# A change to a kernel

A Trainium2 kernel in raw Bass. Each change is traced through the code before it is run; then its result is given, and at the end why.

## The inputs

From the reference program:

~~~python
kernel_name = 'mk_vit_tower_d1_tok_img512_r4_301ed6'
~~~

The reference program's inputs, by name, type and shape:

~~~text
x: float32 [128, 2, 104, 104]
L0_tok_gamma: float32 [10, 104, 104]
L0_tok_beta: float32 [10, 104, 104]
L0_tok_W: float32 [128, 10, 8, 8]
L0_tok_b: float32 [128]
L0_attn_Wq: float32 [128, 128]
L0_attn_Wv: float32 [128, 128]
L0_attn_Wk: float32 [128, 128]
L0_ffn_Ws: float32 [128, 8]
L0_ffn_bs: float32 [8]
L0_ffn_W1: float32 [8, 128, 512]
L0_ffn_b1: float32 [8, 512]
L0_ffn_W2: float32 [8, 512, 128]
L0_ffn_b2: float32 [8, 128]
~~~

## The kernel

This version passes the check below. Parts that the changes do not touch are left out, as marked.

~~~python
from contextlib import ExitStack
import numpy as np
import concourse.bass as bass
from concourse import mybir
F32 = mybir.dt.float32
BF16 = mybir.dt.bfloat16
F16 = mybir.dt.float16
I32 = mybir.dt.int32
ALU = mybir.AluOpType
ACT = mybir.ActivationFunctionType
AX = mybir.AxisListType
IMAGES = 128
# ... lines 13 to 27 left out
TRIPLES = -(-IMAGES // 3)
# ... lines 29 to 105 left out
        self.psum = nc.alloc_psum_tensor("bank", [128, 8, 512], F32)
# ... lines 107 to 121 left out
def tokens(nc, kept, hnT, a):
    with ExitStack() as ctx:
# ... lines 124 to 176 left out
        s_set, s_idb = sem("constants_set"), sem("ident_cast")
# ... lines 178 to 210 left out
        with nc.Block() as block:
# ... lines 212 to 269 left out
            def _(act):
# ... lines 271 to 304 left out
                def write_hnT(q):
# ... lines 306 to 311 left out
                    def images(i, first, count, image, of_three):
                        return bass.AP(tensor=turned.tensor, offset=turned.offset + D * i + image,
                                       ap=[step, [D, count], [3, TRIPLES if of_three == 2 else TRIPLES - 1], [1, of_three]])
                    def pair_columns(at, stride, count):
                        first = groups[:, at:at + 1, :]
                        return bass.AP(tensor=first.tensor, offset=first.offset,
                                       ap=[first.ap[0], [1, count], [TRIPLE, TRIPLES], [stride, 2]])
# ... lines 319 to 324 left out
                    nc.scalar.activation(groups[:, X_H0 + t:X_H0 + t + n, 0:TRIPLES - 1].unsqueeze(3), images(0, t, n, 2, 1),
# ... lines 326 to 620 left out
def attention(nc, kept, hnT, ffn, plan, experts, a):
    with ExitStack() as ctx:
        def sb(name, shape, dt=F32):
            return ctx.enter_context(nc.sbuf_tensor("attn_" + name, shape, dt))
        def sem(name):
            return nc.alloc_semaphore("attn_" + name)
        HINS = 3
        KEYS = HEAD + 1
        TAILS = 3 * TAIL
        N = [TAILS, HEAD, HEAD, HEAD]
        ROWS = [TAILS, 128, 128, 128]
        X_AT = [X_T0, X_H1, X_H2, X_H0]
        E_T, E_1 = 0, TAILS
        E_0 = E_1 + HEAD
        E_0T, E_Z0 = E_0 + HEAD, E_0 + TOKENS
        E_1T = BANK
        E_Z1 = E_1T + TAIL
        E_2T = E_Z1 + 2 * TAIL
        E_2 = E_2T + TAIL
        E_COLS = E_2 + HEAD
        TAIL_COLUMNS = [E_0T, E_1T - TAIL, E_Z1]
        O_AT = 5 * BANK - (D + 1)
        upper_bf = sb("upper_bf", [128, 128], BF16)
        ones_bf = sb("ones_bf", [128, 128], BF16)
        tri_bf = sb("tri_bf", [128, 2, 128], BF16)
        w_s0 = sb("w_s_centred", [128, EXPERTS])
        d_mean = sb("one_128th", [128, 128])
        p_hi, p_lo = (sb(n, [128, 3, D], F16) for n in ("projection_hi", "projection_lo"))
        x_hi, x_lo = (sb(n, [128, 2, TRIPLE], F16) for n in ("x_hi", "x_lo"))
        tqk = sb("tanh_qk", [128, 2, TRIPLE])
        qk_hi, qk_lo = (sb(n, [128, 2, TRIPLE], F16) for n in ("qk_hi", "qk_lo"))
        v1 = sb("tanh_v_and_twos", [128, TILES, D + 1])
        e = sb("exp_scores", [128, E_COLS])
        hin = sb("h_in", [128, HINS, TILES, D])
        den = sb("denominators", [128, TILES])
        pay = sb("payload", [128, RING, TILES, PAY])
        bn6 = sb("bn_stats2", [128, 2, BATCH, TILES, 6])
        ve, root, term = (sb(n, [128, BATCH, TILES]) for n in ("var_eps2", "rstd2", "newton_term"))
        hT = sb("h_transposed", [128, 2, TILES * D])
        lb = sb("logits", [128, BATCH, TILES, EXPERTS])
        d = sb("logits_less_max", [128, BATCH, TILES, EXPERTS])
        w, m, m2 = (sb("tie_order", [128, BATCH, TILES, EXPERTS]), sb("max_logit", [128, BATCH, TILES]),
                    sb("first_max", [128, BATCH, TILES]))
        oh = sb("one_hot", [128, BATCH * TILES + 1, EXPERTS], BF16)
        ex = lb
        se = sb("sum_exp", [128, 2, BATCH, TILES])
        rr, pos = sb("ranks", [128, BATCH * TILES, EXPERTS]), sb("position", [128, BATCH * TILES])
        idx = sb("row_index", [128, 4, BATCH * TILES], I32)
        W_RING = 3
        w_ffn = sb("w_ffn_f32", [128, W_RING, EXPERTS * D])
        b2 = w_ffn[0:96, 0:3, :]
        b2_mid = w_ffn[0:96, 0, 0:EXPERTS * D // 2].bitcast(BF16)
        TR = TILES * EXPERTS
        flat_psum = kept.psum[:, :, :].rearrange("p b c -> p (b c)")
        qk_ps = kept.psum[:, 0:2, 0:TRIPLE]
        v_ps, t_ps = kept.banks[2], kept.banks[6]
        s_ps = flat_psum[:, 3 * BANK:3 * BANK + E_COLS]
        o_ps = flat_psum[:, O_AT:O_AT + TILES * (D + 1)]
        o = o_ps.rearrange("p (k e) -> p k e", e=D + 1)
        lg_ps, rk_ps = kept.banks[7][:, 0:BATCH * TR], kept.banks[7][:, BATCH * TR:BATCH * TR + (BATCH * TILES + 1) * EXPERTS]
        s_init, s_qkps, s_tqk, s_qk = sem("a_init"), sem("qk_ps"), sem("tanh_qk"), sem("qk_lo")
        s_qkhi = sem("qk_hi")
        s_phi, s_plo, s_xhi, s_xlo = sem("projection_hi"), sem("projection_lo"), sem("x_hi"), sem("x_lo")
        s_vps, s_v = sem("v_ps"), sem("tanh_v")
        s_sps, s_e, s_ops = sem("scores_ps"), sem("exp_scores"), sem("o_ps")
        s_hin = [sem(f"h_in{i}") for i in range(HINS)]
        s_tail, s_h2, s_bn = sem("h2_tails"), sem("h2"), sem("bn2")
        s_root, s_rs = sem("newton_step"), sem("rstd2")
        s_tps, s_hT, s_lg, s_lb = sem("hT_ps"), sem("hT"), sem("logits_ps"), sem("logits_read")
        s_choice, s_place, s_placed = sem("choice_step"), sem("place_step"), sem("placed")
        s_ex, s_rk, s_rk_read = sem("exp_logits"), sem("ranks_ps"), sem("ranks_read")
        s_b2, s_b2_step = sem("b2_loaded"), sem("b2_step")
        s_den, s_w_hi, s_w_lo = sem("denominators"), sem("w_hi"), sem("w_lo")
        s_cs, s_ws0 = sem("w_s_means"), sem("w_s_centred")
        s_w = [sem(f"w_part_loaded{i}") for i in range(W_RING)]
        s_sc = [sem(f"scattered{i}") for i in range(4)]
        INIT_V, INIT_SCORES, INITS = 1, 8, 18
        CHOICE, PLACE = 6, 5
        NEWTON = 3
        MOMENTS = 3
        ROOT = MOMENTS + 1 + 3 * NEWTON
# ... lines 702 to 708 stand in the diff
            return BATCHES[b][1]
        def batch_ending(n):
            ends = [b for b, (first, count) in enumerate(BATCHES) if first + count - 1 == n]
            return ends[0] if ends else None
        def batch_of(p):
            return next(b for b, (first, count) in enumerate(BATCHES) if first <= p < first + count)
        RING_AT, before = [], {}
        last_in = [None] * RING
        for first, count in BATCHES:
            at = 0 if not RING_AT else RING_AT[-1] + BATCHES[len(RING_AT) - 1][1]
            at = 0 if at + count > RING else at
            RING_AT.append(at)
            for p in range(first, first + count):
                before[p] = last_in[at + p - first]
                last_in[at + p - first] = p
        def slot(p):
            b = batch_of(p)
            return RING_AT[b] + p - BATCHES[b][0]
        def rows_of(p, k):
            return 0 if p == TRIPLES - 1 and k == 3 else ROWS[k]
        def scattered(b):
            return 16 * sum(rows_of(p, k) > 0 for c in range(b % 4, b + 1, 4)
                            for p in range(BATCHES[c][0], sum(BATCHES[c])) for k in range(TILES))
        def loads_of(p):
            return 4 if p < TRIPLES - 1 else 3
        def w_part(n):
            i, at = divmod(n - W_FIRST, W_EVERY)
            if at or not 0 <= i < 2 * FC:
                return None
            names, c = ("w2_hi", "w2_lo") if i >= FC else ("w1_hi", "w1_lo"), i % FC
            return w_ffn[:, i % W_RING, :], ffn[names[0]][c][:, :], ffn[names[1]][c][:, :], i
        with nc.Block() as block:
            @block.sync
            def _(sp):
                def load(p):
                    r, h, images = p % HINS, kept.h, min(3, IMAGES - 3 * p)
                    if p >= HINS:
                        sp.wait_ge(s_h2, p - HINS + 1)
                    sp.dma_start(hin[:, r, 1:1 + images, :], h[3 * p:3 * p + images, 0:128 * D]
                                 .rearrange("b (t e) -> t b e", e=D)).then_inc(s_hin[r], 16)
                    for k, image in ((1, 0), (2, 1), (0, 2)):
                        if image < images:
                            sp.dma_start(hin[TAIL * k:TAIL * (k + 1), r, 0, :], h[3 * p + image:3 * p + image + 1, HEAD * D:]
                                         .rearrange("b (t e) -> (b t) e", e=D)).then_inc(s_hin[r], 16)
                def load_w(i):
                    if i < W_RING:
                        sp.wait_ge(s_b2_step, 7)
                    else:
                        sp.wait_ge(s_w_lo, i - W_RING + 1)
                    src, c = a["w2" if i >= FC else "w1"], i % FC
                    sp.dma_start(w_ffn[:, i % W_RING, :], src[:, c * EXPERTS * D:(c + 1) * EXPERTS * D])\
                        .then_inc(s_w[i % W_RING], 16)
                for p in range(TRIPLES):
                    load(p)
                    if p == 0:
                        sp.dma_start(b2[:, 0, :], a["b2"].broadcast_to([96, EXPERTS * D])).then_inc(s_b2, 16)
                    if p == W_FIRST:
                        for i in range(W_RING):
                            load_w(i)
                    i, at = divmod(p - W_FIRST - 5, W_EVERY)
                    if at == 0 and 0 <= i < 2 * FC - W_RING:
                        load_w(i + W_RING)
                load_rows = experts.loader(sp)
                sp.wait_ge(plan.s_early, 1)
                sp.wait_ge(s_xhi, experts.over)
                sp.wait_ge(s_xlo, experts.over)
                for b in range(EARLY_BATCH - 3, EARLY_BATCH + 1):
                    sp.wait_ge(s_sc[b % 4], scattered(b))
                for j in range(EARLY_SLOTS):
                    load_rows(0, j)
                plan.fill(sp)
                for b in range(len(BATCHES) - 4, len(BATCHES)):
                    sp.wait_ge(s_sc[b % 4], scattered(b))
                experts.load_later(sp, load_rows)
            @block.gpsimd
            def _(pool):
                pool.wait_ge(s_init, INITS)
                last_row = pool.to_reg(DUMMY - 1)
                def scatter(b):
                    first, n = BATCHES[b]
# ... lines 789 to 803 left out
            def _(act):
                nc.scalar.preload_act_table(ACT.Exp)
                nc.scalar.activation(p_hi[:, :, :], kept.w_qkv[:, :, :], ACT.Copy, scale=W_SCALE).then_inc(s_phi, 1)
                def x_high(p):
                    if p >= 2:
                        act.wait_ge(s_vps, p - 1)
                    if p == TRIPLES - 1:
# ... lines 811 to 847 left out
                for n in range(STEPS):
                    if 0 <= n - 1 < TRIPLES:
                        exp_scores(n - 1)
                    if n < TRIPLES:
                        qk_high(n)
                    if 0 <= n - 2 < TRIPLES:
                        copy_hT(n - 2)
                    if n < TRIPLES:
                        tanh_v(n)
                    if n + 2 < TRIPLES:
                        x_high(n + 2)
                    if (part := w_part(n)) is not None:
# ... lines 860 to 862 left out
                    if n + 1 < TRIPLES:
                        tanh_qk(n + 1)
                    if (b := batch_ending(n - 3)) is not None:
                        exp_logits(b)
                    if n >= EXPERTS_AT:
                        experts.peeled(experts_step, n - EXPERTS_AT)
                experts.rest_unrolled(experts_step, STEPS - EXPERTS_AT)
            @block.vector
            def _(dve):
# ... lines 872 to 893 left out
                def more_inits():
# ... lines 895 to 903 left out
                    none = (TRIPLES - 1) * TRIPLE + X_H0
# ... lines 905 to 929 left out
                def add_attended(p):
# ... lines 931 to 934 left out
                    if before[p] is not None:
# ... lines 936 to 990 left out
                def read_logits(b):
                    first, n = BATCHES[b]
                    at = RING_AT[b]
                    dve.wait_ge(s_lg, first + n)
                    dve.wait_ge(s_rs, b + 1)
                    rs = pay[:, at:at + n, :, D + 1].unsqueeze(3).broadcast_to([128, n, TILES, EXPERTS])
                    lg = lg_ps[:, 0:n * TR].rearrange("p (j k x) -> p j k x", j=n, k=TILES)
                    if b >= 1:
                        dve.wait_ge(s_place, PLACE * (b - 1) + 2)
                    nc.vector.tensor_tensor(lb[:, 0:n, :, :], lg, rs, ALU.mult).then_inc(s_lb, 1)
                def thirds(b):
                    n = groups_of(b)
                    return ((0, n - 1, 0), (n - 1, 1, 1)) if b == len(BATCHES) - 1 else ((0, n, 0),)
                def choose(b):
                    n, done = groups_of(b), CHOICE * b
                    dve.wait_ge(s_lb, b + 1)
                    nc.vector.tensor_tensor(flat(lb, n), flat(lb, n), over_batch(kept.b_s[:, :], n), ALU.add)\
                        .then_inc(s_choice, 1)
                    dve.wait_ge(s_choice, done + 1)
                    nc.vector.tensor_reduce(flat1(m, n), flat(lb, n), AX.X, ALU.max).then_inc(s_choice, 1)
                    dve.wait_ge(s_choice, done + 2)
                    if b >= 1:
                        dve.wait_ge(s_ex, b)
                    nc.vector.tensor_tensor(flat(d, n), flat(lb, n), over_experts(flat1(m, n), n), ALU.subtract)\
                        .then_inc(s_choice, 1)
                    dve.wait_ge(s_choice, done + 3)
                    for at, count, valid in thirds(b):
                        rank_of = kept.col((C_VALID, C_LAST)[valid], TR).rearrange("p (k x) -> p k x", k=TILES).unsqueeze(1)\
                            .broadcast_to([128, count, TILES, EXPERTS])
                        last = nc.vector.scalar_tensor_tensor(out=w[:, at:at + count, :, :], in0=d[:, at:at + count, :, :],
                                                              scalar=0.0, in1=rank_of, op0=ALU.is_equal, op1=ALU.mult)
                    last.then_inc(s_choice, 1)
                    dve.wait_ge(s_choice, done + 4)
                    nc.vector.tensor_reduce(flat1(m2, n), flat(w, n), AX.X, ALU.max).then_inc(s_choice, 1)
                    dve.wait_ge(s_choice, done + 5)
                    if b >= 1:
                        dve.wait_ge(s_rk, b)
                        if n < groups_of(b - 1):
                            nc.vector.memset(oh[:, TILES * n, :], 0.0)
                    nc.vector.scalar_tensor_tensor(out=oh[:, 0:TILES * n, :], in0=flat(w, n), scalar=0.5,
                                                   in1=over_experts(flat1(m2, n), n), op0=ALU.max, op1=ALU.is_equal)\
                        .then_inc(s_choice, 1)
                def read_ranks(b):
                    tiles = TILES * groups_of(b)
                    rk = rk_ps[:, 0:tiles * EXPERTS].rearrange("p (k x) -> p k x", x=EXPERTS)
                    run, run_next = kept.run[b % 2], kept.run[(b + 1) % 2]
                    dve.wait_ge(s_rk, b + 1)
                    if b >= 1:
                        dve.wait_ge(s_placed, b)
                    nc.vector.tensor_tensor(rr[:, 0:tiles, :], rk, over_batch(run[:, :], groups_of(b)), ALU.add)\
                        .then_inc(s_place, 1)
                    nc.vector.tensor_tensor(run_next[:, :], run[:, :], rk_ps[:, tiles * EXPERTS:(tiles + 1) * EXPERTS], ALU.add)\
                        .then_inc(s_rk_read, 1)
                def place(b):
                    first, n = BATCHES[b]
                    at, done, tiles = RING_AT[b], PLACE * b, TILES * n
                    dve.wait_ge(s_ex, b + 1)
                    nc.vector.tensor_reduce(flat1(se[:, 0], n), flat(ex, n), AX.X, ALU.add).then_inc(s_place, 1)
                    dve.wait_ge(s_place, done + 1)
                    nc.vector.tensor_tensor(rr[:, 0:tiles, :], rr[:, 0:tiles, :], oh[:, 0:tiles, :], ALU.mult)\
                        .then_inc(s_place, 1)
                    dve.wait_ge(s_place, done + 2)
                    nc.vector.tensor_scalar(flat1(se[:, 1], n), flat1(se[:, 0], n), W_SCALE, None, ALU.mult)\
                        .then_inc(s_place, 1)
                    dve.wait_ge(s_place, done + 3)
                    nc.vector.tensor_reduce(pos[:, 0:tiles], rr[:, 0:tiles, :], AX.X, ALU.add).then_inc(s_place, 1)
                    dve.wait_ge(s_place, done + 4)
                    nc.vector.reciprocal(pay[:, at:at + n, :, D + 2], se[:, 1, 0:n, :])
                    dve.wait_ge(s_place, done + 5)
                    if b >= 4:
                        dve.wait_ge(s_sc[b % 4], scattered(b - 4))
                    for at, count, outside in thirds(b):
                        of = slice(TILES * at, TILES * (at + count))
                        last = nc.vector.tensor_tensor(idx[:, b % 4, of].rearrange("p (j k) -> p j k", k=TILES),
                                                       pos[:, of].rearrange("p (j k) -> p j k", k=TILES),
                                                       kept.col(C_OUT + TILES * outside, TILES).unsqueeze(1)
                                                       .broadcast_to([128, count, TILES]), ALU.add)
                    last.then_inc(s_placed, 1)
                experts_step = experts.vector(dve, LAST_RUN)
                for n in range(STEPS):
                    placing, choosing, rooting = (batch_ending(n - lag) for lag in (4, 3, 2))
                    if n == TABLE_AT:
                        plan.early_table(dve)
                    if placing is not None:
                        read_ranks(placing)
                    if choosing is not None and placing is None:
                        read_logits(choosing)
                    if n == 0:
                        x_low(1)
                        more_inits()
                    if n < TRIPLES:
                        qk_low(n)
                    if 0 <= n - 1 < TRIPLES:
                        add_attended(n - 1)
                    if choosing is not None:
                        if placing is not None:
                            place(placing)
                            read_logits(choosing)
                        choose(choosing)
                    if rooting is not None:
                        rstd(rooting)
                    if placing is not None and choosing is None:
                        place(placing)
                    if 0 <= n - 1 < TRIPLES:
                        moments(n - 1)
                    if n == 1:
                        centre_w_s()
                    if n + 2 < TRIPLES:
                        x_low(n + 2)
                    split_b2(n)
                    if (part := w_part(n)) is not None:
                        whole, hi, lo, i = part
                        dve.wait_ge(s_w_hi, i + 1)
                        nc.vector.scalar_tensor_tensor(out=lo, in0=whole, scalar=W_SCALE, in1=hi, op0=ALU.mult,
                                                       op1=ALU.subtract).then_inc(s_w_lo, 1)
                    if n == COUNT_AT:
                        plan.early_count(dve, kept.run[(EARLY_BATCH + 1) % 2][0:SLOTS, :])
                    if n == COLUMNS_AT:
                        plan.early_columns(dve)
                    if n == SHARES_AT:
                        plan.early_shares(dve)
                    if n == TABLE_AT + 1:
                        plan.early_words(dve)
                    if n >= EXPERTS_AT:
                        experts.peeled(experts_step, n - EXPERTS_AT)
                experts.rest_unrolled(experts_step, STEPS - EXPERTS_AT)
            @block.tensor
            def _(pe):
                def mean_w_s():
                    pe.wait_ge(s_init, INITS)
                    nc.tensor.matmul(rk_ps[:, 0:EXPERTS], d_mean[:, :], kept.w_s[:, :], start=True, stop=True)\
                        .then_inc(s_cs, 1)
                def queries_keys(p):
                    hi, lo = x_hi[:, p % 2, :], x_lo[:, p % 2, :]
                    pe.wait_ge(s_xlo, p + 1)
                    if p >= 1:
                        pe.wait_ge(s_tqk, p)
                    else:
                        pe.wait_ge(s_plo, 1)
                    for k in range(2):
                        nc.tensor.matmul(qk_ps[:, k, :], p_hi[:, k, :], hi, start=True, stop=False)
                        nc.tensor.matmul(qk_ps[:, k, :], p_hi[:, k, :], lo, start=False, stop=False)
                        last = nc.tensor.matmul(qk_ps[:, k, :], p_lo[:, k, :], hi, start=False, stop=True)
                    last.then_inc(s_qkps, 1)
                def values(p):
                    hi, lo = x_hi[:, p % 2, :], x_lo[:, p % 2, :]
                    if p >= 1:
                        pe.wait_ge(s_v, p)
                    else:
                        pe.wait_ge(s_init, INIT_V)
                    for k in range(TILES):
                        at, v = slice(X_AT[k], X_AT[k] + N[k]), v_ps[0:N[k], k * D:(k + 1) * D]
                        nc.tensor.matmul(v, hi[:, at], p_hi[:, 2, :], start=True, stop=False)
                        nc.tensor.matmul(v, hi[:, at], p_lo[:, 2, :], start=False, stop=False)
                        last = nc.tensor.matmul(v, lo[:, at], p_hi[:, 2, :], start=False, stop=True)
                    last.then_inc(s_vps, 1)
                def scores(p):
                    def products(at, keys, n_keys, x, n, last=False):
                        k_hi, k_lo = (t[:, 1, keys:keys + n_keys] for t in (qk_hi, qk_lo))
                        q_hi, q_lo = (t[:, 0, x:x + n] for t in (qk_hi, qk_lo))
                        s = s_ps[0:n_keys, at:at + n]
                        nc.tensor.matmul(s, k_hi, q_hi, start=True, stop=False)
                        nc.tensor.matmul(s, k_hi, q_lo, start=False, stop=False)
                        nc.tensor.matmul(s, k_lo, q_hi, start=False, stop=last)
                    def mask(at, kind, n):
                        return nc.tensor.matmul(s_ps[0:n, at:at + n], kept.ident_bf[0:n, 0:n], tri_bf[0:n, kind, 0:n],
                                                start=False, stop=True)
                    pe.wait_ge(s_qk, 2 * (p + 1))
                    if p >= 1:
                        pe.wait_ge(s_e, p)
                    else:
                        pe.wait_ge(s_init, INIT_SCORES)
                    products(E_T, X_T0, TAILS, X_T0, TAILS)
                    mask(E_T, 1, TAILS)
                    products(E_1, X_H1, HEAD, X_H1, HEAD)
                    mask(E_1, 0, HEAD)
                    products(E_0, X_H0, HEAD, X_H0, TOKENS)
                    mask(E_0, 0, HEAD)
                    if p >= 1:
                        pe.wait_ge(s_tail, (TILES - 1) * p)
                    products(E_1T, X_H1, HEAD, X_T0 + TAIL, TAIL, True)
                    products(E_2T, X_H2, HEAD, X_T0 + 2 * TAIL, TOKENS)
                    mask(E_2, 0, HEAD).then_inc(s_sps, 1)
                def attend(p):
                    pe.wait_ge(s_e, p + 1)
                    pe.wait_ge(s_v, p + 1)
                    if p >= 1:
                        pe.wait_ge(s_h2, p)
                    else:
                        pe.wait_ge(s_init, INITS)
                    for i, (at, k) in enumerate(zip(TAIL_COLUMNS, (3, 1, 2))):
                        nc.tensor.matmul(o[0:TAILS, 0, :], e[0:KEYS, at:at + TAILS], v1[0:KEYS, k, :], start=i == 0, stop=False)
                    nc.tensor.matmul(o[0:TAILS, 0, :], e[0:TAILS, E_T:E_T + TAILS], v1[0:TAILS, 0, :], start=False, stop=True)
                    for k, at in ((1, E_1), (2, E_2), (3, E_0)):
                        last = nc.tensor.matmul(o[0:HEAD, k, :], e[0:KEYS, at:at + HEAD], v1[0:KEYS, k, :], start=True, stop=True)
                    last.then_inc(s_ops, 1)
                def transposes(p):
                    pe.wait_ge(s_h2, p + 1)
                    if p >= 1:
                        pe.wait_ge(s_hT, p)
                    for k in range(TILES):
                        n = N[k]
                        last = nc.tensor.transpose(t_ps[:, k * D:k * D + n], pay[0:n, slot(p), k, 0:D],
                                                   kept.const[0:n, C_ID:C_ID + n])
                    last.then_inc(s_tps, 1)
                def logits(p):
                    b = batch_of(p)
                    pe.wait_ge(s_hT, p + 1)
                    if p == 0:
                        pe.wait_ge(s_ws0, 1)
                    if p == BATCHES[b][0] and b >= 1:
                        pe.wait_ge(s_lb, b)
                    for k in range(TILES):
                        at = (p - BATCHES[b][0]) * TR + k * EXPERTS
                        last = nc.tensor.matmul(lg_ps[:, at:at + EXPERTS], hT[:, p % 2, k * D:(k + 1) * D],
                                                w_s0[:, :], start=True, stop=True)
                    last.then_inc(s_lg, 1)
                def ranks(b):
                    tiles = TILES * groups_of(b)
                    pe.wait_ge(s_choice, CHOICE * (b + 1))
                    if b >= 1:
                        pe.wait_ge(s_rk_read, b)
                    rk = rk_ps[:, 0:(tiles + 1) * EXPERTS].rearrange("p (k x) -> p k x", x=EXPERTS)
                    nc.tensor.matmul(rk, upper_bf[:, :], oh[:, 0:tiles + 1, :], start=True, stop=False)
                    for k in range(tiles):
                        after = tiles - k
                        last = nc.tensor.matmul(rk[:, k + 1:, :], ones_bf[:, :], oh[:, k, :].unsqueeze(1)
                                                .broadcast_to([128, after, EXPERTS]), start=False,
                                                stop=k == tiles - 1)
                    last.then_inc(s_rk, 1)
                experts_step = experts.tensor(pe, s_rk_read)
                queries_keys(0)
                for n in range(STEPS):
                    if n < TRIPLES:
                        values(n)
                    if 0 <= n - 1 < TRIPLES:
                        attend(n - 1)
                    if n + 1 < TRIPLES:
                        queries_keys(n + 1)
                    if 0 <= n - 2 < TRIPLES:
                        if (b := batch_ending(n - 4)) is not None:
                            pe.wait_ge(s_rk_read, b + 1)
                        if n == TABLE_AT:
                            pe.wait_ge(plan.s_early, 1)
                        logits(n - 2)
                    if n == 1:
                        mean_w_s()
                    if n < TRIPLES:
                        scores(n)
                    if 0 <= n - 1 < TRIPLES:
                        transposes(n - 1)
                    if (b := batch_ending(n - 3)) is not None:
                        ranks(b)
                    if n == ROW_AT:
                        plan.early_row_of_columns(pe)
                    if n >= EXPERTS_AT:
                        experts.peeled(experts_step, n - EXPERTS_AT)
                experts.rest_unrolled(experts_step, STEPS - EXPERTS_AT)
class Plan:
    def __init__(self, nc, ctx, kept, table):
        def sb(name, shape, dt=F32):
            return ctx.enter_context(nc.sbuf_tensor("plan_" + name, shape, dt))
        def sem(name):
            return nc.alloc_semaphore("plan_" + name)
        run_i = sb("run_i", [1, EXPERTS], I32)
        n_i = sb("slots_i", [SLOTS, 2, EXPERTS], I32)
        f = sb("expert_rows", [SLOTS, 5, EXPERTS])
        early = sb("early_slots", [SLOTS, EXPERTS + 1])
        early_jump = sb("early_slot_jumps", [SLOTS, EXPERTS])
        early_row = sb("early_rows_of_first", [SLOTS, 1])
        le = sb("expert_order", [SLOTS, EXPERTS, EXPERTS])
        nle = sb("slots_before", [SLOTS, EXPERTS, EXPERTS])
        ge = sb("slot_past_expert", [SLOTS, EXPERTS])
        gd = sb("slot_jumps", [SLOTS, EXPERTS])
        sl = sb("slot_columns", [SLOTS, 5])
        xs = sb("slot_experts", [1, 4, LATER])
        wi = sb("words_i", [1, 3, WORDS], I32)
        early_ps = kept.banks[7][0:1, BANK - 2 * EARLY_SLOTS:BANK]
        later_ps = kept.banks[1][0:1, SLOT:SLOT + 2 * LATER]
        pad = sb("padding", [128, 2, PAY])
        s_pad, s_p, s_counted, s_fill = sem("padding_set"), sem("plan_step"), sem("counts_final"), sem("padding_stored")
        s_early_col, s_early_row, self.s_early = sem("early_columns"), sem("early_row"), sem("early_table")
        s_col, s_row, self.s_later, self.s_words = sem("later_columns"), sem("later_row"), sem("later_table"), sem("words")
        self.s_early_words = s_early_words = sem("early_words")
        self.s_fill = s_fill
        s_later, s_early, s_words = self.s_later, self.s_early, self.s_words
        c = kept.const[0:SLOTS, :]
        s = c[:, C_ID0 + 1:C_ID0 + 2]
        desc = c[:, C_DESC:C_DESC + EXPERTS]
        sq = [SLOTS, EXPERTS, EXPERTS]
        steps = 0
        def link(dve, ins):
            nonlocal steps
            steps += 1
            ins.then_inc(s_p, 1)
            dve.wait_ge(s_p, steps)
        def slots_of(dve, run, more):
            link(dve, nc.vector.tensor_tensor(f[:, 0, :], run, c[:, C_RUN0:C_RUN0 + EXPERTS], ALU.subtract))
            link(dve, nc.vector.tensor_scalar(f[:, 1, :], f[:, 0, :], float(more), None, ALU.add))
            link(dve, nc.vector.tensor_copy(n_i[:, 0, :], f[:, 1, :]))
            link(dve, nc.vector.tensor_scalar(n_i[:, 1, :], n_i[:, 0, :], int(np.log2(SLOT)), None, ALU.arith_shift_right))
            link(dve, nc.vector.tensor_copy(f[:, 2, :], n_i[:, 1, :]))
        def columns(dve):
            link(dve, nc.vector.tensor_tensor(nle[:, :, :], le[:, :, :], f[:, 2, :].unsqueeze(1).broadcast_to(sq), ALU.mult))
            link(dve, nc.vector.tensor_reduce(f[:, 3, :], nle[:, :, :], AX.X, ALU.add))
            link(dve, nc.vector.tensor_tensor(ge[:, :], f[:, 3, :], s.broadcast_to([SLOTS, EXPERTS]), ALU.is_le))
            nc.vector.tensor_reduce(sl[:, 0:1], ge[:, :], AX.X, ALU.add)
            link(dve, nc.vector.tensor_tensor(gd[:, :], ge[:, :], f[:, 4, :], ALU.mult))
            nc.vector.tensor_scalar(sl[:, 1:2], sl[:, 0:1], float(EXPERTS - 1), None, ALU.min)
            link(dve, nc.vector.tensor_reduce(sl[:, 2:3], gd[:, :], AX.X, ALU.add))
            link(dve, nc.vector.scalar_tensor_tensor(out=sl[:, 3:4], in0=s, scalar=float(SLOT), in1=sl[:, 2:3],
                                                     op0=ALU.mult, op1=ALU.add))
        def early_count(dve, run):
            nc.vector.memset(pad[:, :, 0:D + 3], 0.0).then_inc(s_pad, 1)
            nc.vector.memset(pad[:, :, D + 3:PAY].bitcast(I32), NOBODY).then_inc(s_pad, 1)
            nc.vector.tensor_tensor(le[:, :, :], desc.unsqueeze(1).broadcast_to(sq), desc.unsqueeze(2).broadcast_to(sq),
                                    ALU.is_ge)
            slots_of(dve, run, 0)
            link(dve, nc.vector.tensor_scalar(f[:, 4, :], f[:, 2, :], -float(SLOT), float(REGION), ALU.mult, ALU.add))
        def early_columns(dve):
            columns(dve)
            nc.vector.tensor_copy(sl[:, 4:5], sl[:, 3:4]).then_inc(s_early_col, 1)
        def early_shares(dve):
            n, before = f[:, 2, :], f[:, 3, :]
            dve.wait_ge(s_early_col, 1)
            nc.vector.memset(early[:, EXPERTS:], 0.0)
            link(dve, nc.vector.tensor_tensor(f[:, 0, :], n, before, ALU.subtract))
            link(dve, nc.vector.tensor_scalar(f[:, 1, :], f[:, 0, :], float(EARLY_SLOTS), 0.0, ALU.add, ALU.max))
            link(dve, nc.vector.tensor_tensor(early[:, 0:EXPERTS], f[:, 1, :], n, ALU.min))
            nc.vector.tensor_tensor(early_jump[:, :], early[:, 1:], early[:, 0:EXPERTS], ALU.subtract)
            link(dve, nc.vector.tensor_scalar(early_row[:, :], early[:, 0:1], float(SLOT), None, ALU.mult))
        def row_of_columns(pe, ready, row, rows, done):
            pe.wait_ge(ready, 1)
            for n, col in enumerate((1, 4)):
                last = nc.tensor.matmul(row[:, n * rows:(n + 1) * rows], sl[:, col:col + 1],
                                        kept.const[0:SLOTS, C_ID:C_ID + rows], start=True, stop=True)
# ... lines 1327 to 1381 left out
class Experts:
    LAST = 4
    COUNT, JUMPS, COLUMNS, ROW, WORDS_AT = 6, 7, 8, 9, 10
    def __init__(self, nc, kept, hnT, table, ffn, plan, out):
        self.nc, self.kept, self.table, self.ffn, self.plan, self.out = nc, kept, table, ffn, plan, out
        used = 0
        def cut(columns, dt=F32):
            nonlocal used
            n = columns if dt is F32 else columns // 2
            used += n
            part = hnT[:, used - n:used]
            return part if dt is F32 else part.bitcast(dt)
# ... lines 1394 to 1625 left out
def build(nc, out, **a):
    kept = Kept(nc)
    with nc.sbuf_tensor("hnT", [128, TRIPLES * TRIPLE], F32) as hnT:
# ... lines 1629 to 1698 left out
~~~

## The check

Each version is built for the chip and then run in the instruction-level simulator with its race detector on. The run must end, and the outputs must be finite and agree with the reference within bounds. A version can fail by a data race, a semaphore race, a deadlock, NaN or inf, wrong values, a read of memory that it has not written, or a refusal by the build. The simulator fills memory that was never written with NaN and refuses most reads of bytes that still belong to an earlier tile.

## Change 1, to the kernel above

~~~diff
--- before.py
+++ after.py
@@ -702,7 +702,7 @@
         STEPS = TRIPLES + 4
         COUNT_AT = sum(BATCH_SIZES[:EARLY_BATCH + 1]) + 4
         COLUMNS_AT, ROW_AT, TABLE_AT, SHARES_AT = COUNT_AT + 1, COUNT_AT + 2, COUNT_AT + 3, COUNT_AT + 6
-        EXPERTS_AT = TRIPLES
+        EXPERTS_AT = TRIPLES - 3
         LAST_RUN = kept.run[len(BATCHES) % 2][0:SLOTS, :]
         W_FIRST, W_EVERY = 7, 4
         def groups_of(b):
~~~

### Trace

1. The diff has one hunk. `EXPERTS_AT = TRIPLES` becomes `TRIPLES - 3`. With IMAGES = 128, TRIPLES = 43 and STEPS = 47, so the constant goes from 43 to 40. It is used on ACT, DVE and PE in `if n >= EXPERTS_AT: experts.peeled(experts_step, n - EXPERTS_AT)` and in `experts.rest_unrolled(experts_step, STEPS - EXPERTS_AT)`. Peeled steps go from 0..3 to 0..6, and the unrolled rest starts at 7 instead of 4. Touched are the expert stage's PSUM banks, its buffers cut from hnT, LAST_RUN, and the order against attention. No shape or name changes.

2. Are all expert steps still issued once? Before: steps 0..3 at n = 43..46, then 4 onward. After: steps 0..6 at n = 40..46, then 7 onward. All three engines use the same constant, so none is skipped or repeated.

3. Does the early count read LAST_RUN too soon? `COUNT` is 6, which now falls at n = 46. `batch_ending(46 - 4)` is the last batch, and DVE calls `read_ranks(placing)` near the start of that same step, ahead of `experts.peeled`. Issue order therefore fits, and a wait on s_rk_read could be met. Steps 7..10 come after the loop. The unseen wait inside the count cannot be confirmed.

4. Can the SP gather fill hnT while attention still reads it? SP holds it with `sp.wait_ge(s_xhi, experts.over)` and the same for s_xlo. The last x_low(42) and x_high(42) are issued at n + 2 = 42, so at n = 40, in both cases ahead of `experts.peeled(..., 0)`. Even `over` = 43 closes no cycle by itself: x_high(42) needs s_vps >= 41, from values(40), which PE issues at the start of n = 40. SP's load(42) needs s_h2 >= 40, from add_attended(39), at n = 40 on DVE before the expert step. The gathers are ordered and can start.

5. Which PSUM banks are free at expert step 0? Attention holds `qk_ps` in banks 0 and 1, `v_ps` in bank 2, scores and `o_ps` across banks 3 to 5 (start 3·BANK, `O_AT` ending at 5·BANK + 3(D + 1)), `t_ps` in bank 6 and logits and ranks in bank 7. All eight are taken.

6. Old placement, PE at n = 43: queries_keys(42) was issued at n = 41 and values(42), scores(42) at n = 42. Before scores(42), `pe.wait_ge(s_qk, 2 * (p + 1))` reached 86, which follows the tanh read of banks 0 and 1. attend(42) waits `s_v` >= 43, which follows the read of bank 2. So at the first expert step PE already knew banks 0..2 were drained, with no wait of the expert code's own.

7. New placement, PE at n = 40: values(40), attend(39), queries_keys(41), logits(38), scores(40), transposes(39), then expert step 0. queries_keys(41) has just written banks 0 and 1, and PE's next wait for their reader, `pe.wait_ge(s_tqk, p)` with p = 42, comes in n = 41. Bank 2 holds values(40); its wait `pe.wait_ge(s_v, p)` comes with values(41). Banks 3 and 4 hold scores(40), not yet followed by a wait on `s_e` = 41. Bank 6 awaits copy_hT(39). An expert matmul in steps 0..2 lands in a bank whose ACT or DVE read is outstanding.

8. Could the expert code wait itself? `experts.tensor(pe, s_rk_read)` is the only attention semaphore handed to its PE side; s_tqk, s_v, s_e and s_h2 are not. Had it waited in step 0 for the final tanh of triple 42, PE would block at n = 40 ahead of queries_keys(42) at n = 41, and that would hang. The body of the step is left out, so which bank it writes first is not printed.

9. The Trainium skill's PSUM page says two engines on one bank and quadrant at once raise a collision even at disjoint columns, so spare columns such as those past TRIPLE give no safety. That holds unless steps 0..2 write nothing to PSUM.

10. What of s_rk_read? Its last increment needs ranks(last), issued by PE at n = 45. If an expert step waits for the final count at step 3 or 4, legal at old n = 46 or 47, it now sits at n = 43 or 44, ahead of ranks on the same queue: a hang. The step number is unseen.

11. Weighing: the counts and the hnT loads survive the move, but the PSUM banks do not, since attention still uses every one through n = 42 and the printed orderings that freed banks 0..2 come later than n = 40. The unguarded bank access is met from n = 40; the possible hang on s_rk_read comes later. The forecast is a data race on PSUM, with a hang as the main alternative.

Verdict before the run: it fails with a data race (chance of passing: 13 in 100).

### Result

The version failed with a data race.

~~~text
PsumBankConflict: PSUM bank conflict (core 0): PE WRITE(bank) and the earlier Activation READ(bank) both use PSUM bank 0, partitions 0-31, and nothing orders them: the earlier instruction is Activation instruction #858 and engine PE is only synchronized with Activation instructions through #856.
Prior Instruction I-7337 : ACT Activation wait:S[attn_qk_lo]>=84 out=[dt.float32@attn_tanh_qk_set:[[1014, 128], [1, 1014]]] in=[dt.float32@bank_set:[[4096, 128], [512, 2], [1, 507]], 0, 0.0078125, 0] func=ActivationFunctionType.Tanh  update:S[attn_tanh_qk]++1
Current Instruction I-17537 :  PE Matmult wait:S[ffn_x_n]>=1 out=[dt.float32@bank_set:[[4096, 128], [1, 128]]] in=[dt.float32@constants_set:[[615, 128], [1, 128]], dt.float32@hnT_set+4224:[[21801, 128], [1, 128]]] start_tensor_calc=True stop_tensor_calc=True is_transpose=True tile_size=(128, 128) tile_position=(0, 0) 
~~~

## Why change 1 failed

Another version passed the same check. Against the failing version:

~~~diff
--- before.py
+++ after.py
@@ -702,7 +702,7 @@
         STEPS = TRIPLES + 4
         COUNT_AT = sum(BATCH_SIZES[:EARLY_BATCH + 1]) + 4
         COLUMNS_AT, ROW_AT, TABLE_AT, SHARES_AT = COUNT_AT + 1, COUNT_AT + 2, COUNT_AT + 3, COUNT_AT + 6
-        EXPERTS_AT = TRIPLES - 3
+        EXPERTS_AT = TRIPLES - 2
         LAST_RUN = kept.run[len(BATCHES) % 2][0:SLOTS, :]
         W_FIRST, W_EVERY = 7, 4
         def groups_of(b):
@@ -1071,8 +1071,6 @@
                     placing, choosing, rooting = (batch_ending(n - lag) for lag in (4, 3, 2))
                     if n == TABLE_AT:
                         plan.early_table(dve)
-                    if placing is not None:
-                        read_ranks(placing)
                     if choosing is not None and placing is None:
                         read_logits(choosing)
                     if n == 0:
@@ -1080,6 +1078,8 @@
                         more_inits()
                     if n < TRIPLES:
                         qk_low(n)
+                    if placing is not None:
+                        read_ranks(placing)
                     if 0 <= n - 1 < TRIPLES:
                         add_attended(n - 1)
                     if choosing is not None:
@@ -1225,6 +1225,8 @@
                         values(n)
                     if 0 <= n - 1 < TRIPLES:
                         attend(n - 1)
+                    if (b := batch_ending(n - 4)) is not None:
+                        ranks(b)
                     if n + 1 < TRIPLES:
                         queries_keys(n + 1)
                     if 0 <= n - 2 < TRIPLES:
@@ -1239,8 +1241,6 @@
                         scores(n)
                     if 0 <= n - 1 < TRIPLES:
                         transposes(n - 1)
-                    if (b := batch_ending(n - 3)) is not None:
-                        ranks(b)
                     if n == ROW_AT:
                         plan.early_row_of_columns(pe)
                     if n >= EXPERTS_AT:
~~~

The cause is `EXPERTS_AT = TRIPLES - 3`. The message's PE instruction transposes hnT into bank 0 after `wait:S[ffn_x_n]>=1`. The ACT instruction reads banks 0 and 1 into `attn_tanh_qk_set` after `attn_qk_lo` >= 84 = 2·42, so it is likely tanh_qk(42).

PE writes those banks in queries_keys(42), issued at n = 41, after `pe.wait_ge(s_tqk, p)` with p = 42, which covers tanh_qk(41) only. The first printed waits that cover tanh_qk(42) come at n = 42: `pe.wait_ge(s_e, p + 1)` = 42 in attend(41), since ACT issues exp_scores(41) after tanh_qk(42), and then `pe.wait_ge(s_qk, 2 * (p + 1))` = 86 in scores(42). A bank-0 write after queries_keys(42) and before those waits is expert step 1, at n = 41. `ffn_x_n` did not close the gap: PE was ordered through Activation #856, and the reader is #858.

Hunk 1 of the repair cures it: at `TRIPLES - 2`, step 1 runs at n = 42, behind scores(42). In the first kernel step 0 itself ran at n = 43, behind it too.

The rule comes from the message, and the Trainium skill's PSUM page agrees: a TensorE write and a ScalarE read of one bank and quadrant at once raise a hardware error and give the reader wrong data. A chip could be harmed whenever the two overlap; not run.

The trace in hindsight. The forecast was right. Step 7 decided it, with step 6 naming the lost protection. Step 7 is false in "steps 0..2" as far as banks 0 and 1 go: at n = 42 scores(42) waits for 86 before step 2, so only steps 0 and 1 precede that wait. Step 11's "attention still uses every one through n = 42" fails likewise for those two banks, and its "met from n = 40" should be n = 41 for the reported pair.

Steps 3, 4, 8 and 10 leaned on left-out lines. Step 10's "old n = 47" does not exist: the loop ends at n = 46, and step 4 ran after it in the first kernel. Step 10's possible hang is absent from the passing version: there ranks(last) is issued at n = 46, after steps 3 and 4 at n = 44 and 45, and the run ends.

To carry over. When a stage is moved earlier into a software-pipelined loop and reuses PSUM banks, find the producer's wait that covers the last reader of each bank, and check that the new first write stays behind it on the PE queue.
